# A change to a kernel

A Trainium2 kernel in raw Bass. Each change is traced through the code before it is run; then its result is given, and at the end why.

## The inputs

The reference program's inputs, by name, type and shape:

~~~text
x: float32 [32, 96, 48, 48]
L0_conv_in_proj_w: float32 [96, 96]
L0_conv_in_proj_b: float32 [96]
L0_conv_skip_w: float32 [1, 1, 5]
L0_conv_skip_b: float32 [1]
L0_conv_conv2d_w: float32 [96, 1, 3, 3]
L0_conv_conv2d_b: float32 [96]
L0_conv_local_w: float32 [96, 1, 3, 3]
L0_conv_local_b: float32 [96]
L0_conv_bn_gamma: float32 [96]
L0_conv_bn_beta: float32 [96]
L0_conv_x_proj_w: float32 [2, 38, 96]
L0_conv_dt_projs_w: float32 [2, 96, 6]
L0_conv_dt_projs_b: float32 [2, 96]
L0_conv_A_logs: float32 [192, 16]
L0_conv_Ds: float32 [192]
L0_conv_norm_gamma: float32 [96]
L0_conv_norm_beta: float32 [96]
L0_conv_out_proj_w: float32 [96, 96]
L0_conv_out_proj_b: float32 [96]
L0_ffn_W1: float32 [384, 96]
L0_ffn_b1: float32 [384]
L0_ffn_W2: float32 [96, 384]
L0_ffn_b2: float32 [96]
L1_conv_weight: float32 [96, 96, 3, 3]
L1_conv_bias: float32 [96]
L1_conv_offset_w: float32 [18, 96, 3, 3]
L1_conv_offset_b: float32 [18]
L1_conv_mask_w: float32 [9, 96, 3, 3]
L1_conv_mask_b: float32 [9]
L1_ffn_W1: float32 [384, 96]
L1_ffn_b1: float32 [384]
L1_ffn_W2: float32 [96, 384]
L1_ffn_b2: float32 [96]
~~~

## The kernel

This version passes the check below. Parts that the changes do not touch are left out, as marked.

~~~python
import numpy as np
import concourse.bass as bass
from concourse import mybir
from contextlib import ExitStack
F32 = mybir.dt.float32
BF16 = mybir.dt.bfloat16
F16 = mybir.dt.float16
FP8 = mybir.dt.float8e5
I32 = mybir.dt.int32
ALU = mybir.AluOpType
ACT = mybir.ActivationFunctionType
AX = mybir.AxisListType
IMAGES, C, H, W = 32, 96, 48, 48
L = H * W
PH, PW = H + 2, W + 2
CH = 8 * W
NCH = L // CH
P = 128
NT = L // P
K, N, DTR = 2, 16, 6
SC = 2 * CH
NSC = L // SC
HID = 4 * C
NHID = HID // P
TAPS = 9
CENTRE = (H // 2) * W + W // 2
MAGIC = 1.5 * 2.0 ** 23
LOG_MAX = 78.28
# ... lines 29 to 34 stand in the diff
    c = {}
    c["ident"] = np.eye(P, dtype=np.float32)
    c["centring"] = (np.eye(C) - 1.0 / C).astype(np.float32)
    c["mean"] = np.full((C, C), 1.0 / C, np.float32)
    c["ones"] = np.ones((P, P), np.float32)
    j, i = np.meshgrid(np.arange(P), np.arange(P), indexing="ij")
    c["before"] = (j < i).astype(np.float32)
# ... lines 42 to 52 left out
    c["border"] = np.ones((1, PH, PW), np.float32)
    c["border"][:, 0] = c["border"][:, -1] = 0
# ... lines 55 to 60 stand in the diff
    return ap.rearrange("p (u v) -> p u v", v=CH)
def build_program(nc, I, out, B=IMAGES):
    with ExitStack() as top:
        def sbt(ctx, name, shape, dt=F32):
            return ctx.enter_context(nc.sbuf_tensor(name, shape, dt))
        def sems(ctx, *names):
            got = {n: ctx.enter_context(nc.semaphore(n)) for n in names}
            return got
        ps = top.enter_context(nc.psum_tensor("ps", [P, 8, 512], F32))
        sorted_dram = nc.dram_tensor("sorted_rows", [L, C], F32, kind="Internal").ap()
        yrows_dram = nc.dram_tensor("scan_rows", [L, C], F32, kind="Internal").ap()
        local_dram = nc.dram_tensor("local_all", [B, C, L], F32, kind="Internal").ap()
        c_dram = nc.dram_tensor("c_rows", [2, N, SC], F32, kind="Internal").ap()
        mamba_dram = nc.dram_tensor("mamba_all", [B, C, L], F32, kind="Internal").ap()
# ... lines 75 to 89 stand in the diff
        b2h = [sb(f"b2h{i}", [C, 1], FP8) for i in range(2)]
        zsum = sb("zsum", [C, B])
        gate = sb("gate", [C, B])
        stats = sb("stats", [C, B * NCH, 6])
        bn_scale = sb("bn_scale", [C, 1])
# ... lines 95 to 106 stand in the diff
        COL = {n: i for i, n in enumerate(
            ["conv_b", "local_b", "bn_g", "bn_b", "dt_b0", "dt_b1", "ds0", "ds1", "n_g", "n_b", "out_b", "skip_b",
             "def_b", "ds"])}
        col = {n: cols[:, i:i + 1] for n, i in COL.items()}
        skip_w = cols[:, 20:25]
        conv_w = cols[:, 30:39]
        local_w = cols[:, 40:49]
# ... lines 114 to 138 left out
        with ExitStack() as ctx:
            aug = sbt(ctx, "aug", [C, C + 1])
            scaled = sbt(ctx, "scaled", [C, TAPS, C + 1])
            shifts = sbt(ctx, "shifts", [C, 5, C])
            pickf = sbt(ctx, "pickf", [C, NG, P])
# ... lines 144 to 161 stand in the diff
                def _(sp):
                    for dst, name in loads:
                        sp.dma_start(flat(dst), I[name]).then_inc(S["w_loaded"], 16)
                    for j, g, k in spread:
                        src = I["a_log"][g * GS:(g + 1) * GS, k * N + j:(k + 1) * N:NG]
                        sp.dma_start(a_log[j * GS:(j + 1) * GS, k, :, g], src, allow_slow_non_contiguous=True).then_inc(S["w_loaded"], 16)
                @block.tensor
                def _(pe):
                    pe.wait_ge(S["w_loaded"], 16 * (len(loads) + len(spread)))
                    pe.wait_ge(S["w_scaled"], 1)
                    for t in range(TAPS):
                        m = pe.transpose(ps[0:C + 1, t // 4, (t % 4) * C:(t % 4 + 1) * C], scaled[:, t, :], ident[0:C, 0:C])
                    m.then_inc(S["w_turned"], 1)
                    for k in range(K):
                        m = pe.matmul(ps[0:C, 4 + k, 0:C], xp_dt[:, k, :], dt_w[:, k, :], start=True, stop=True)
                    m.then_inc(S["w_dtprod"], 1)
                @block.scalar
                def _(act):
                    act.wait_ge(S["w_loaded"], 16 * (len(loads) + len(spread)))
                    act.wait_ge(S["w_cap"], 1)
# ... lines 182 to 187 stand in the diff
                    act.activation(pick[:], pickf[:], ACT.Copy)
# ... lines 189 to 201 stand in the diff
                    dve.wait_ge(S["w_loaded"], 16 * (len(loads) + len(spread)))
                    dve.tensor_scalar(a_log[:], a_log[:], LOG_MAX, None, ALU.min).then_inc(S["w_cap"], 1)
                    for t in range(TAPS):
# ... lines 205 to 211 stand in the diff
                                                 in1=band[:], op0=ALU.mult, op1=ALU.add).then_inc(S["w_band"], 1)
                    dve.tensor_tensor(col["ds"], col["ds0"], col["ds1"], ALU.add)
                    dve.tensor_scalar(col["n_g"], col["n_g"], -0.5 / C, None, ALU.mult)
                    for i in range(2):
                        dve.tensor_copy(b1h[i][:], b1f[i][:], saturate=False)
                        dve.tensor_copy(b2h[i][:], b2f[i][:], saturate=False).then_inc(S["w_dve"], 1)
                    dve.wait_ge(S["w_dve"], 2)
# ... lines 219 to 222 left out
        with ExitStack() as loop:
            M = pass_one_memory(sbt, loop)
            S = sems(loop, "n_x", "n_ctr", "n_sq", "n_var", "n_inv", "n_xn", "n_conv", "n_silu", "n_pad", "a_step", "v_step",
# ... lines 226 to 230 left out
                     *[f"s_dtr{g}" for g in range(CG)], *[f"s_dxr{g}" for g in range(CG)],
                     *[f"s_crep{i}" for i in range(CRING)],
                     "s_breps", "s_decay", "s_carried", "s_drive", "s_scanned", "s_weighted",
                     "s_added", "s_y", "s_yturned", "s_yrows", "s_ystored",
# ... lines 235 to 241 stand in the diff
                        mamba=mamba_dram, c=c_dram)
            with ExitStack() as ctx:
                F = sems(top, "f_border")
                with nc.Block() as block:
                    @block.sync
                    def _(sp):
                        sp.dma_start(M["xn"][C:C + 1].rearrange("p a b -> p (a b)"), I["border"]).then_inc(F["f_border"], 16)
# ... lines 249 to 266 left out
            if B - 3 >= LAPS:
                with nc.Fori(0, (B - 3) // LAPS, hint_back_edge=True) as group:
                    image = LAPS * group + alone
# ... lines 270 to 273 left out
        with ExitStack() as ctx:
# ... lines 275 to 278 left out
            S = sems(top, "m_mv", "m_dev", "m_inv", "m_scale", "m_prod", "m_z", "m_zs", "m_max", "m_diff", "m_exp",
                     "m_sum", "m_mean")
            tmp = sbt(ctx, "tmp_bn", [C, 2])
            with nc.Block() as block:
                @block.vector
                def _(dve):
                    dve.bn_aggr(mv[:], stats[:].rearrange("p a b -> p (a b)")).then_inc(S["m_mv"], 1)
                    dve.tensor_scalar(zsum[:], zsum[:], 1.0 / L, None, ALU.mult).then_inc(S["m_mean"], 1)
# ... lines 287 to 289 left out
                    dve.tensor_tensor(bn_scale[:], tmp[:, 0:1], col["bn_g"], ALU.mult).then_inc(S["m_scale"], 1)
                    dve.wait_ge(S["m_scale"], 1)
                    dve.tensor_tensor(tmp[:, 1:2], mv[:, 0:1], bn_scale[:], ALU.mult).then_inc(S["m_prod"], 1)
# ... lines 293 to 303 left out
                def _(act):
                    act.wait_ge(S["m_mv"], 1)
                    act.activation(tmp[:, 0:1], mv[:, 1:2], ACT.Sqrt, bias=eps5[0:C]).then_inc(S["m_dev"], 1)
# ... lines 307 to 313 left out
                    pe.matmul(ps[0:C, 0, 0:B], band[:], zsum[:], start=True, stop=True).then_inc(S["m_z"], 1)
            nc.all_engine_barrier()
# ... lines 316 to 322 stand in the diff
            names = ("p_local", "p_mamba", "p_x", "p_silu", "p_gate", "p_mix", "p_proj", "p_x1", "p_ctr1", "p_sq1", "p_var1", "p_rs1",
                     "p_xq1", "p_hid", "p_rnd", "p_bias", "p_quant", "p_lin1", "p_yr1", "p_yb1", "p_x2",
# ... lines 325 to 329 left out
            S = sems(loop, *names)
            got = [S[f"p_got{i}"] for i in range(GRING)]
            own = [s for s in S.values() if s not in got]
            with ExitStack() as ctx:
                Z = sems(top, "z_set", "z_done")
                zero_rows = sbt(ctx, "zero_rows", [PH, CORNERS * C])
                with nc.Block() as block:
                    @block.vector
# ... lines 338 to 343 stand in the diff
                    @block.sync
                    def _(sp):
                        sp.wait_ge(Z["z_set"], 3)
                        for table in tables:
                            for r in range(PH):
# ... lines 349 to 355 stand in the diff
                                     allow_slow_non_contiguous=True).then_inc(Z["z_done"], 16)
# ... lines 357 to 363 stand in the diff
            pass_two(nc, ps, S, M, weights, dram, B + 3, lambda r: 0 <= r - 2 < B,
                     lambda r: r - 2)
            clear(own, got)
Q = K * NSC
NG, CG = 4, 3
GS = C // CG
ROUND = NG * CG
STEPS = Q * ROUND
HC = 4
# ... lines 373 to 396 left out
def pass_one_memory(sbt, ctx):
    b = lambda name, shape, dt=F32: sbt(ctx, name, shape, dt)
# ... lines 399 to 405 stand in the diff
        rank_o=b("rank_o", [P, NT], I32), rank_s=b("rank_s", [P, NT], I32), rank_e=b("rank_e", [P, NT], I32),
        xs=b("xs", [C, L]), y=b("y", [C, L]),
        mag=b("mag", [C, SC]), one_e=b("one_e", [C, SC]), rel=b("rel", [C, SC]), rest=b("rest", [C, SC]),
        bq=b("bq", [C, 2, SC], BF16), cq=b("cq", [2 * N, SC]),
        dtr=b("dtr", [P, 2, CG, SC]), dxr=b("dxr", [P, 2, CG, SC]), crep=b("crep", [P, CRING, SC]),
        decay=b("decay", [P, 3, SC]), h=b("h", [P, HR, SC]), hc=b("hc", [P, HC, SC]), carry=b("carry", [P, 2, ROUND]))
def pass_one(nc, ps, S, M, Wt, dram, e_image, s_image, o_image, n_image, laps):
# ... lines 413 to 415 left out
    BY, BS, BV = 0, 6, 7
    col, ident = Wt["col"], Wt["ident"]
    x, xn, xpad, sim, rows, unit = (M[n] for n in ("x", "xn", "xpad", "sim", "rows", "unit"))
    inv, newton, squares = (M["work"][:, i, :] for i in range(3))
    eout = (M["eout"][:], M["work"][:, 0:2, :].rearrange("p a b -> p (a b)"))
# ... lines 421 to 425 left out
    dtr, dxr, crep, decay, h, hc = (M[n] for n in ("dtr", "dxr", "crep", "decay", "h", "hc"))
    chunk = lambda c: slice(c * CH, (c + 1) * CH)
    third = lambda c: slice(c * SC, (c + 1) * SC)
    flat = ps[:].rearrange("p b c -> p (b c)")
    def wide(first, parts, n=SC):
        return flat[0:parts, first * 512:first * 512 + n]
    pieces = [(0, 512), (512, SC)]
    def direction(q):
        q = q % Q
        return q // NSC, (q % NSC if q < NSC else NSC - 1 - q % NSC)
# ... lines 436 to 457 left out
    each.update(o_rows=NCH + 1, n_x=16, s_rows=16, s_ystored=16 * len(backs), s_y=Q, s_dtx=R, s_relu=R, s_r1=R,
                o_stored=16 * NCH, o_scatter=16 * NT, e_gather=16 * NT, e_saved0=32, e_saved1=16)
    def past(name):
        return lap[0] * each[name]
    def before(q):
# ... lines 463 to 476 left out
    def bank_of(kind, i):
        return 2 + 2 * (use[lap[0], kind, i] % 2)
    def wait_free(pe, kind, i):
# ... lines 480 to 482 left out
        i, kind, n = order_of_use[at - 2]
        name = {"dt": "s_relu", "bc": "s_r1", "step": "s_scanned", "back": "s_yrows", "eback": "e_out",
                "seq": "s_xs"}[kind]
        pe.wait_ge(S[name], each[name] * i + (rounds.index(n) if kind in ("dt", "bc") else n) + 1)
# ... lines 487 to 494 left out
    with nc.Block() as block:
        @block.sync
        def _(sp):
            def spread(q, src, rep, done):
                for g in range(CG):
                    for j in range(NG):
                        sp.dma_start(rep[j * GS:(j + 1) * GS, q % 2, g, :],
                                     src[g * GS:(g + 1) * GS, :]).then_inc(S[f"{done}{g}"], 16)
            def spread_steps(q):
                sp.wait_ge(S["s_sum"], before(q) + 1)
# ... lines 505 to 507 left out
                sp.wait_ge(S["s_dtx"], before(q) + 1)
                spread(q, mag, dxr, "s_dxr")
            def spread_c(g):
# ... lines 511 to 513 left out
                if g >= CRING:
                    sp.wait_ge(S["s_weighted"], CG * (g - CRING + 1))
# ... lines 516 to 519 left out
            def store_c(q):
                sp.wait_ge(S["s_cq"], before(q) + 1)
# ... lines 522 to 568 left out
        def _(pe):
            def steps_of(q):
                wait_free(pe, "dt", q)
                if q == Q:
                    pe.wait_ge(S["s_xs"], past("s_xs") + 1)
# ... lines 574 to 586 stand in the diff
                if not E or i:
                    pe.wait_ge(S["s_y"], past("s_y") + i - E + NSC + 1)
# ... lines 589 to 612 left out
            def replicate(s):
                q, ng, cg = cut(s)
# ... lines 615 to 617 left out
                for a, b in pieces:
                    m = pe.matmul(wide(bank_of("step", s), P)[:, a:b], Wt["pick"][:, ng, :], bq[:, q % 2, a:b],
                                  start=True, stop=True)
                m.then_inc(S["s_breps"], 1)
            def add_state(v):
                q, ng, cg = cut(v)
                pe.wait_ge(S["s_weighted"], v + 1)
# ... lines 625 to 631 stand in the diff
                c, part = sub_chunk(s, NORM, 3)
                if c is not None and part == 0:
                    if c == 0:
                        pe.wait_ge(S["n_x"], past("n_x") + 16)
                        if E:
                            pe.wait_ge(S["e_saved1"], past("e_saved1") + 16)
                        if O:
# ... lines 639 to 649 stand in the diff
                        pe.wait_ge(S["n_xn"], past("n_xn") + min(c + 2, NCH))
                        if c >= 1:
                            pe.wait_ge(S["n_silu"], past("n_silu") + c)
# ... lines 653 to 659 stand in the diff
                        m.then_inc(S["n_conv"], 1)
            def order(s):
# ... lines 662 to 697 left out
            def local_conv(s):
                c, part = sub_chunk(s, LOCAL, LPARTS)
                if c is not None and part < LPARTS - 1:
                    if part == 0 and c >= 1:
                        pe.wait_ge(S["o_local"], past("o_local") + c)
                    elif part == 0 and lap[0]:
# ... lines 704 to 710 stand in the diff
                        m.then_inc(S["o_lconv"], 1)
# ... lines 712 to 735 left out
        def _(act):
            act.preload_act_table_set("natural_log_exp_and_others")
            steps = [0]
            def magnitude(q):
# ... lines 740 to 745 left out
                act.activation(mag[:], wide(bank_of("dt", q), C), ACT.Abs, bias=bias).then_inc(S["s_abs"], 1)
# ... lines 747 to 749 left out
                act.activation(rel[:], wide(bank_of("dt", q), C), ACT.Relu, bias=bias).then_inc(S["s_relu"], 1)
# ... lines 751 to 755 left out
                act.activation(one_e[:], mag[:], ACT.Identity, bias=Wt["ones"][0:C, 0:1]).then_inc(S["s_one"], 1)
            def logarithm(q):
                act.wait_ge(S["s_err"], before(q) + 1)
                act.activation(one_e[:], one_e[:], ACT.Ln).then_inc(S["s_log"], 1)
            def inputs(q):
# ... lines 761 to 766 left out
                act.activation(bq[:, q % 2, :], wide(bank_of("bc", q), C), ACT.Copy).then_inc(S["s_hi"], 1)
                act.activation(cq[:], wide(bank_of("bc", q), 2 * N), ACT.Copy).then_inc(S["s_cq"], 1)
            def middle(q):
                act.wait_ge(S["s_r1"], before(q) + 1)
                act.activation(bq[32:64, q % 2, :], rest[32:64, :], ACT.Copy)
                act.activation(bq[64:96, q % 2, :], rest[64:96, :], ACT.Copy).then_inc(S["s_mid"], 1)
            def lower(q):
                act.wait_ge(S["s_r2"], before(q) + 1)
                act.activation(bq[64:96, q % 2, :], rest[64:96, :], ACT.Copy).then_inc(S["s_lo"], 1)
            def rows_of(i):
# ... lines 777 to 783 left out
                act.activation(srows[:, TPS * c + 5, :], at[:, 512:512 + C], ACT.Copy).then_inc(S["s_yrows"], 1)
            def sequence(i):
# ... lines 786 to 789 left out
                act.activation(xs[:, third(i)], wide(bank_of("seq", i), C), ACT.Copy).then_inc(S["s_xs"], 1)
            def decays(s):
                q, ng, cg = cut(s)
                if ng == 0 and (q >= 1 or lap[0]):
                    act.wait_ge(S[f"s_dtr{cg}"], 16 * NG * (R * lap[0] + q))
                if past("s_scanned") + s >= 3:
                    act.wait_ge(S["s_scanned"], past("s_scanned") + s - 2)
                act.activation(decay[:, s % 3, :], dtr[:, q % 2, cg, :], ACT.Exp,
                               scale=Wt["a_neg"][:, direction(q)[0], ng, cg:cg + 1]).then_inc(S["s_decay"], 1)
# ... lines 799 to 925 left out
        def _(dve):
# ... lines 927 to 936 left out
                dve.tensor_tensor(rest[:], wide(bank_of("bc", q), C), bq[:, q % 2, :],
                                  ALU.subtract).then_inc(S["s_r1"], 1)
            def drives(s):
                q, ng, cg = cut(s)
# ... lines 941 to 945 left out
            def recurrence(v):
                q, ng, cg = cut(v)
# ... lines 948 to 954 left out
                first = 0.0
                if q % NSC:
                    dve.wait_ge(S["s_carried"], kept_until(v - ROUND))
                    first = carry[:, (q - 1) % 2, v % ROUND:v % ROUND + 1]
# ... lines 959 to 967 left out
                    dve.scalar_tensor_tensor(out=y[:, part], in0=xs[:, part], scalar=col["ds"],
                                             in1=wide(BY, C), op0=ALU.mult, op1=ALU.add).then_inc(S["s_y"], 1)
# ... lines 970 to 1081 left out
        def _(pool):
# ... lines 1083 to 1090 left out
            def step_inputs(q):
                pool.wait_ge(S["s_sum"], before(q) + 1)
                pool.tensor_tensor(mag[:], rel[:], xs[:, span(q)], ALU.mult).then_inc(S["s_dtx"], 1)
            def remainder_low(q):
                pool.wait_ge(S["s_mid"], before(q) + 1)
# ... lines 1096 to 1107 left out
            def ties(s):
                t, _ = sub_chunk(s, O_CMP, 1, NT)
                if t is not None:
# ... lines 1111 to 1119 left out
                    pool.tensor_scalar(M["same"][:], sim[:, t * P:(t + 1) * P], M["dist"][:, t:t + 1], None,
                                       ALU.is_equal).then_inc(S["o_same"], 1)
                    pool.wait_ge(S["o_same"], past("o_same") + t + 1)
                    pool.tensor_tensor(M["tie"][:, t % 2, :], M["same"][:], Wt["before"][:],
                                       ALU.mult).then_inc(S["o_tie"], 1)
            def pad(s):
                c, part = sub_chunk(s, CONV + 3, 3)
                if c is not None and part == 0:
# ... lines 1128 to 1130 left out
                    pool.tensor_copy(xpad[:, 1 + 8 * c:9 + 8 * c, 1:1 + W],
                                     x[:, chunk(c)].rearrange("p (r x) -> p r x", x=W)).then_inc(S["n_pad"], 1)
# ... lines 1133 to 1144 left out
            for i, s, v in steps_of_lap():
                if O:
                    ties(s)
                if Sc:
# ... lines 1149 to 1152 left out
                    if v >= HC:
                        pool.wait_ge(S["s_added"], v - HC + 1)
                    pool.tensor_tensor(hc[:, v % HC, :], h[:, v % HR, :], crep[:, g % CRING, :],
                                       ALU.mult).then_inc(S["s_weighted"], 1)
# ... lines 1157 to 1178 left out
NPT = L // PT
ROWT = CH // PT
SPLIT = 4
WTILES = 12
def pass_two_memory(sbt, ctx):
# ... lines 1184 to 1190 stand in the diff
        h16=b("h16", [P, 2, NHID, CH], F16), r16=b("r16", [P, 2, NHID, CH], F16), hq=b("hq", [P, 2, NHID, CH], FP8),
        y16=b("y16", [C, 2, CH], F16), z16=b("z16", [C, 2, CH], F16),
# ... lines 1193 to 1196 left out
        G=b("G", [P, GRING, TAPS, CORNERS * C]), cols=b("cols_t", [C, 2, TAPS, CH]), x3=b("x3", [C, L]))
def pass_two(nc, ps, S, M, Wt, dram, stages, has, image):
# ... lines 1199 to 1201 left out
    BM, BN, BV, BH, BT, BW = 0, 1, 2, 3, 5, 7
    col, ident = Wt["col"], Wt["ident"]
    part = lambda c: slice(c * CH, (c + 1) * CH)
    h16, r16, hq, y16, z16 = M["h16"], M["r16"], M["hq"], M["y16"], M["z16"]
# ... lines 1206 to 1215 left out
    def of_e(w):
        r, c = divmod(w - 2, NCH)
        return (r, c) if has(r) else None
# ... lines 1219 to 1246 left out
    def slot(g):
        return g % GRING
# ... lines 1249 to 1254 left out
    KIND = {"c": 0, "e": 1}
# ... lines 1256 to 1259 left out
    def positions(dve, first, last, idx, wts, splits):
# ... lines 1261 to 1279 left out
        dve.tensor_scalar(idx[:, r], up[:, 0], float(PW + 1), None, ALU.add).then_inc(S["p_idx"], 1)
# ... lines 1281 to 1287 left out
    with nc.Block() as block:
        @block.sync
        def _(sp):
            outs = stored = 0
            for w in range(PERIODS):
                c, d, f, n = of_c(w), of_d(w), of_f(w), next_one(w)
                if w % NCH == LASTP - 1 and n is not None:
                    if c is not None:
                        sp.wait_ge(S["p_mix"], nth(of_c, w) + 1)
                    sp.dma_start(M["local"][:], dram["local"][image(n)]).then_inc(S["p_local"], 16)
                    if c is not None:
                        sp.wait_ge(S["p_proj"], nth(of_c, w) + 1)
                    sp.dma_start(M["mix"][:], dram["mamba"][image(n)]).then_inc(S["p_mamba"], 16)
# ... lines 1301 to 1312 left out
                if f is not None:
# ... lines 1314 to 1316 left out
                    sp.dma_start(dram["out"][image(f[0])][:, part(f[1])], M["x3"][:, part(f[1])]).then_inc(S["p_out"], 16)
                    outs += 1
                if w % NCH == LASTP - 1 and n is not None:
                    if c is not None:
                        sp.wait_ge(S["p_x2"], nth(of_c, w) + 1)
                    sp.dma_start(M["x_t"][:], dram["x"][image(n)]).then_inc(S["p_x"], 16)
# ... lines 1323 to 1327 left out
        def _(pool):
            for g in issued:
# ... lines 1330 to 1337 left out
                for k in range(TAPS):
                    pool.indirect_dma_start(M["G"][:, slot(g), k, :], None, table(r),
                                            bass.IndirectOffsetOnAxis(M["idx"][side(r)][:, t, k:k + 1], 0)
                                            ).then_inc(S[f"p_got{slot(g)}"], 16)
# ... lines 1342 to 1346 left out
        def _(pe):
            def turn_samples(t, part):
                n = 3 * turned_before(t) + part
                if t >= 1:
                    pe.wait_ge(S["p_prod"], 2 * nth(of_tile, t - 1) + min(part, 1) + 1)
# ... lines 1352 to 1358 stand in the diff
                pe.wait_ge(S["p_cols"], 3 * (turned_before(TILES * w) + 1))
                if nth(of_e, w):
                    pe.wait_ge(S["p_xq3"], nth(of_e, w))
                if of_d(w) is not None:
                    pe.wait_ge(S["p_row"], nth(of_d, w) + 1)
# ... lines 1364 to 1381 stand in the diff
                    pe.wait_ge(S[ready], n + 1)
                for j in range(half * NHID // 2, (half + 1) * NHID // 2):
                    u = NHID * i + j
# ... lines 1385 to 1388 left out
            def second(kind, w, w2, done):
# ... lines 1390 to 1396 stand in the diff
                c, d, e, f = of_c(w), of_d(w), of_e(w), of_f(w)
                q = of_q(w) if 6 <= u < 11 else None
                nc_, nd, ne, nf, nq = nth(of_c, w), nth(of_d, w), nth(of_e, w), nth(of_f, w), nth(of_q, w)
# ... lines 1400 to 1404 left out
                if u == 0 and f is not None:
# ... lines 1406 to 1409 left out
                    second("e", w - 1, Wt["w2q"][1], "p_lin3")
                if u == 1 and c is not None:
                    pe.wait_ge(S["p_mix"], nc_ + 1)
                    if w % NCH == LASTP:
# ... lines 1414 to 1420 stand in the diff
                    if ne:
# ... lines 1422 to 1424 left out
                    for r in range(ROWT):
                        m = pe.transpose(ps[0:PT, BN, r * C:(r + 1) * C], M["xflat"][:, r * PT:(r + 1) * PT],
# ... lines 1427 to 1482 left out
        def _(act):
            act.preload_act_table_set("natural_log_exp_and_others")
            def columns(t, third):
# ... lines 1486 to 1489 left out
                if v % TILES == 0 and third == 0 and in_stages(of_e, w):
                    act.wait_ge(S["p_conv"], nth(of_e, w) + 1)
                k = min(4, TAPS - 4 * third)
                act.activation(M["cols"][:, e % 2, 4 * third:4 * third + k, (v % TILES) * P:(v % TILES + 1) * P],
                               ps[0:C, BT + n % 2, 0:k * P].rearrange("p (a b) -> p a b", b=P),
                               ACT.Copy).then_inc(S["p_cols"], 1)
            def square(n, c, bank, sq):
                act.wait_ge(S["p_ctr" + n], c + 1)
                act.activation(sq[:], ps[0:C, bank, 0:CH], ACT.Square).then_inc(S["p_sq" + n], 1)
            def inverse(n, c, rs, eps):
                act.wait_ge(S["p_var" + n], c + 1)
                act.activation(rs[:], ps[0:C, BV, 0:CH], ACT.Ln, bias=eps[0:C]).then_inc(S["p_step"], 1)
# ... lines 1502 to 1504 left out
            def rounded(kind, w, half):
                i = turn[kind, w]
                for j in range(half * NHID // 2, (half + 1) * NHID // 2):
                    act.wait_ge(S["p_hid"], NHID * i + j + 1)
                    act.activation(h16[:, KIND[kind], j, :], ps[:, BH + (NHID * i + j) % 2, 0:CH],
                                   ACT.Copy).then_inc(S["p_rnd"], 1)
            def quantized(kind, w):
                act.wait_ge(S["p_bias"], turn[kind, w] + 1)
# ... lines 1513 to 1516 left out
            for w, u in places:
# ... lines 1518 to 1559 left out
                if u == 8 and c is not None:
                    act.wait_ge(S["p_lin1"], nc_ + 1)
                    act.activation(y16[:, 0, :], ps[0:C, BV, 0:CH], ACT.Copy).then_inc(S["p_yr1"], 1)
# ... lines 1563 to 1570 left out
                if w % NCH == LASTP - 1 and u == 11 and next_one(w) is not None:
                    act.wait_ge(S["p_local"], 16 * (next_before(w) + 1))
                    act.activation(M["local"][:], M["local"][:], ACT.Silu, bias=Wt["bn_shift"][:],
                                   scale=Wt["bn_scale"][:]).then_inc(S["p_silu"], 1)
                    act.preload_act_table_set("natural_log_exp_and_others")
        @block.vector
        def _(dve):
# ... lines 1578 to 1584 left out
            def multiply(g, half):
                r, t = of_tile(g)
                at = 2 * nth(of_tile, g) + half
                if half == 0 and g >= AHEAD:
                    dve.wait_ge(S[f"p_got{slot(g)}"], 16 * TAPS * landed(g))
# ... lines 1590 to 1597 left out
                dve.tensor_tensor(acc[:, 0:n], rows[:, :, 0], by[:, :, 0:1].to_broadcast([P, n, C]),
                                  ALU.mult).then_inc(S["p_half"], 1)
                dve.tensor_tensor(rows[:, :, 1:], rows[:, :, 1:],
                                  by[:, :, 1:].unsqueeze(3).to_broadcast([P, n, CORNERS - 1, C]),
                                  ALU.mult).then_inc(S["p_mul"], 1)
# ... lines 1603 to 1613 left out
            def take(w):
                r, c = of_e(w)
                dve.wait_ge(S["p_conv"], nth(of_e, w) + 1)
# ... lines 1617 to 1620 left out
            def normalize(n, c, bank, rs, dst, done, **cast):
                dve.wait_ge(S["p_rs" + n], c + 1)
                dve.tensor_tensor(dst[:], ps[0:C, bank, 0:CH], rs[:], ALU.mult, **cast).then_inc(S[done], 1)
            def biased(kind, w, b1):
                dve.wait_ge(S["p_rnd"], NHID * (turn[kind, w] + 1))
                if turn_before(kind, w):
                    dve.wait_ge(S["p_quant"], NHID * turn_before(kind, w))
# ... lines 1628 to 1636 left out
            for w, u in places:
                c, d, e, f = of_c(w), of_d(w), of_e(w), of_f(w)
                nc_, nd, ne, nf = nth(of_c, w), nth(of_d, w), nth(of_e, w), nth(of_f, w)
                k, p = divmod(w, NCH)
                t, sub = TILES * w + u // SUBS, u % SUBS
# ... lines 1642 to 1648 stand in the diff
                        dve.wait_ge(S["p_pad"], nd)
                        dve.wait_ge(S["p_turn"], nd)
                    if in_stages(of_c, w - 1):
                        dve.wait_ge(S["p_rs2"], nc_)
                    dve.tensor_tensor(M["xflat"][:], ps[0:C, BM, 0:CH], M["rs"][:], ALU.mult).then_inc(S["p_xn"], 1)
# ... lines 1654 to 1657 left out
                    dve.tensor_tensor(M["mix"][:, part(c[1])], M["mix"][:, part(c[1])], M["local"][:, part(c[1])],
                                      ALU.add).then_inc(S["p_mix"], 1)
# ... lines 1660 to 1689 left out
def lay_out(inputs):
# ... lines 1691 to 1704 left out
    cols = np.zeros((C, 64), np.float32)
    ds = g[z + "Ds"].reshape(K, C)
# ... lines 1707 to 1724 left out
def kernel(**inputs):
# ... lines 1726 to 1729 left out
    I = {k: nc.dram_tensor(f"in_{k}", v.shape, mybir.dt.from_np(v.dtype), kind="ExternalInput").ap()
# ... lines 1731 to 1735 left out
~~~

## The check

Each version is built for the chip and then run in the instruction-level simulator with its race detector on. The run must end, and the outputs must be finite and agree with the reference within bounds. A version can fail by a data race, a semaphore race, a deadlock, NaN or inf, wrong values, a read of memory that it has not written, or a refusal by the build. The simulator fills memory that was never written with NaN and refuses most reads of bytes that still belong to an earlier tile.

## Change 1, to the kernel above

~~~diff
--- before.py
+++ after.py
@@ -29,6 +29,7 @@
 GRING = 4
 AHEAD = 2
 CORNERS = 4
+PAD = P - C
 TABLES = 3
 LAPS = 14
 def shape_constants():
@@ -55,6 +56,8 @@
     c["border"][:, :, 0] = c["border"][:, :, -1] = 0
     c["border"] = c["border"].reshape(1, PH * PW)
     return c
+def widened(w, k=0):
+    return w[:, k * C:k * C + P]
 def banks(ps, first, parts, n):
     return ps[0:parts, first:first + n // CH, 0:CH]
 def halves(ap):
@@ -75,15 +78,15 @@
         tables = [nc.dram_tensor(f"corners_{i}", [PH * PW, CORNERS * C], F32, kind="Internal").ap() for i in range(TABLES)]
         sb = lambda name, shape, dt=F32: sbt(top, name, shape, dt)
         ident = sb("ident", [P, P])
-        centring = sb("centring", [C, C])
-        mean = sb("mean", [C, C])
+        norms = sb("norms", [C, 2 * C + PAD])
+        centring, mean = norms[:, 0:C], norms[:, C:2 * C]
         eps6 = sb("eps6", [P, 1])
         eps5 = sb("eps5", [P, 1])
         w_out = sb("w_out", [C, C])
         cols = sb("cols", [C, 64])
         band = sb("band", [C, C])
         w1q = [sb(f"w1q{i}", [C, HID], FP8) for i in range(2)]
-        w2q = [sb(f"w2q{i}", [P, NHID, C], FP8) for i in range(2)]
+        w2q = [sb(f"w2q{i}", [P, NHID * C + PAD], FP8) for i in range(2)]
         b1q = [sb(f"b1q{i}", [P, NHID]) for i in range(2)]
         b2q = [sb(f"b2q{i}", [C, 1]) for i in range(2)]
         b1h = [sb(f"b1h{i}", [P, NHID], FP8) for i in range(2)]
@@ -95,12 +98,11 @@
         bn_shift = sb("bn_shift", [C, 1])
         early = top.enter_context(ExitStack())
         first = lambda name, shape, dt=F32: sbt(early, name, shape, dt)
-        w_dt = first("w_dt", [C, K, C])
-        w_bc = first("w_bc", [C, K, C])
         pick = first("pick", [C, NG, P], BF16)
-        sel = first("sel", [P, CG, C])
-        w_conv = first("w_conv", [C + 1, TAPS, C])
-        w_local = first("w_local", [C, TAPS, C])
+        sel = first("sel", [P, CG * C + PAD])
+        mats = first("mats", [C + 1, 2 * (K + TAPS) * C + PAD])
+        w_dt, w_bc = mats[0:C], mats[0:C, K * C:]
+        w_conv, w_local = mats[:, 2 * K * C:], mats[0:C, (2 * K + TAPS) * C:]
         a_neg = first("a_neg", [P, K, NG, CG])
         before = first("before", [P, P])
         ones = first("ones", [P, P])
@@ -144,18 +146,18 @@
             xp_dt = sbt(ctx, "xp_dt", [DTR, K, C])
             dt_w = sbt(ctx, "dt_w", [DTR, K, C])
             w1f = [sbt(ctx, f"w1f{i}", [C, HID]) for i in range(2)]
-            w2f = [sbt(ctx, f"w2f{i}", [P, NHID, C]) for i in range(2)]
+            w2f = [sbt(ctx, f"w2f{i}", [P, NHID * C + PAD]) for i in range(2)]
             b1f = [sbt(ctx, f"b1f{i}", [P, NHID]) for i in range(2)]
             b2f = [sbt(ctx, f"b2f{i}", [C, 1]) for i in range(2)]
             a_log = sbt(ctx, "a_log", [P, K, NG, CG])
-            S = sems(top, "w_loaded", "w_scaled", "w_turned", "w_act", "w_dve", "w_dtprod", "w_band", "w_cap")
-            loads = [(ident, "ident"), (centring, "centring"), (mean, "mean"), (w_out, "w_out"), (w_bc, "w_bc"),
+            S = sems(top, "w_loaded", "w_scaled", "w_turned", "w_act", "w_dve", "w_dtprod", "w_band", "w_cap", "w_pad")
+            loads = [(ident, "ident"), (centring, "centring"), (mean, "mean"), (w_out, "w_out"), (w_bc[:, 0:K * C], "w_bc"),
                      (pickf, "pick"), (aug, "w_in"), (cols, "cols"),
                      (before, "before"), (ones, "ones"), (shifts, "shifts"), (xp_dt, "xp_dt"), (dt_w, "dt_w"),
-                     (sel, "sel")]
+                     (sel[:, 0:CG * C], "sel")]
             spread = [(j, g, k) for j in range(NG) for g in range(CG) for k in range(K)]
             for i in range(2):
-                loads += [(w1f[i], f"w1_{i}"), (w2f[i], f"w2_{i}"), (b1f[i], f"b1_{i}"), (b2f[i], f"b2_{i}")]
+                loads += [(w1f[i], f"w1_{i}"), (w2f[i][:, 0:NHID * C], f"w2_{i}"), (b1f[i], f"b1_{i}"), (b2f[i], f"b2_{i}")]
             flat = lambda t: t[:] if len(t.shape) == 2 else t[:].rearrange("p a b -> p (a b)")
             with nc.Block() as block:
                 @block.sync
@@ -182,6 +184,7 @@
                     act.activation(a_neg[:], a_log[:], ACT.Exp).then_inc(S["w_act"], 1)
                     act.wait_ge(S["w_act"], 1)
                     act.mul(a_neg[:], a_neg[:], -1.0)
+                    act.wait_ge(S["w_pad"], 1)
                     for i in range(2):
                         act.activation(w1q[i][:], w1f[i][:], ACT.Copy, saturate=False)
                         act.activation(w2q[i][:], w2f[i][:], ACT.Copy, saturate=False)
@@ -189,13 +192,16 @@
                     act.wait_ge(S["w_turned"], 1)
                     for g in range(3):
                         n = min(4, TAPS - 4 * g)
-                        act.activation(w_conv[:, 4 * g:4 * g + n, :],
-                                       ps[0:C + 1, g, 0:n * C].rearrange("p (a b) -> p a b", b=C), ACT.Copy)
+                        act.activation(w_conv[:, 4 * g * C:(4 * g + n) * C], ps[0:C + 1, g, 0:n * C], ACT.Copy)
                     act.wait_ge(S["w_dtprod"], 1)
                     for k in range(K):
-                        act.activation(w_dt[:, k, :], ps[0:C, 4 + k, 0:C], ACT.Copy)
+                        act.activation(w_dt[:, k * C:(k + 1) * C], ps[0:C, 4 + k, 0:C], ACT.Copy)
                 @block.vector
                 def _(dve):
+                    for w in (norms, sel, mats, *w2f):
+                        m = dve.memset(w[:, w.shape[1] - PAD:], 0.0)
+                    m = dve.memset(mats[C:C + 1, (2 * K + TAPS) * C:2 * (K + TAPS) * C], 0.0)
+                    m.then_inc(S["w_pad"], 1)
                     dve.memset(eps6[:], 1e-6)
                     dve.memset(eps5[:], 1e-5)
                     dve.memset(band[:], 0.0).then_inc(S["w_band"], 1)
@@ -205,7 +211,7 @@
                         m = dve.tensor_scalar(scaled[:, t, :], aug[:], conv_w[:, t:t + 1], None, ALU.mult)
                     m.then_inc(S["w_scaled"], 1)
                     for t in range(TAPS):
-                        dve.tensor_scalar(w_local[:, t, :], ident[0:C, 0:C], local_w[:, t:t + 1], None, ALU.mult)
+                        dve.tensor_scalar(w_local[:, t * C:(t + 1) * C], ident[0:C, 0:C], local_w[:, t:t + 1], None, ALU.mult)
                     for k in range(5):
                         dve.wait_ge(S["w_band"], k + 1)
                         dve.scalar_tensor_tensor(out=band[:], in0=shifts[:, k, :], scalar=skip_w[:, k:k + 1],
@@ -235,7 +241,7 @@
                      "e_gather", "e_sq", "e_var", "e_root", "e_inv", "e_norm", "e_back", "e_out", "e_saved0", "e_saved1", "r_kept")
             dma = [S["o_scatter"], S["e_gather"]]
             own = [s for s in S.values() if s not in dma]
-            weights = dict(ident=ident, centring=centring, mean=mean, ones=ones, before=before, w_conv=w_conv,
+            weights = dict(ident=ident, centring=centring, norms=norms, ones=ones, before=before, w_conv=w_conv,
                            w_local=w_local, w_bc=w_bc, w_dt=w_dt, pick=pick, sel=sel, col=col, a_neg=a_neg, eps5=eps5,
                            eps6=eps6, zsum=zsum, stats=stats)
             dram = dict(x=I["x"], sorted=sorted_dram, yrows=yrows_dram, local=local_dram,
@@ -316,7 +322,7 @@
         early.close()
         with ExitStack() as loop:
             M = pass_two_memory(sbt, loop)
-            w_def = sbt(loop, "w_def", [C, TAPS, C])
+            w_def = sbt(loop, "w_def", [C, TAPS * C + PAD])
             w_off = sbt(loop, "w_off", [C, TAPS, GS])
             off_bias = sbt(loop, "off_bias", [C, 1])
             sel_off = sbt(loop, "sel_off", [C, 3 * TAPS])
@@ -338,6 +344,8 @@
                     def _(dve):
                         dve.memset(w_off[:], 0.0).then_inc(Z["z_set"], 1)
                         dve.memset(off_bias[:], 0.0).then_inc(Z["z_set"], 1)
+                        dve.memset(w_def[:, TAPS * C:], 0.0)
+                        dve.memset(M["wg"][:, C:], 0.0)
                         dve.memset(zero_rows[:], 0.0).then_inc(Z["z_set"], 1)
                         dve.memset(M["xn"][:, 0:PH:PH - 1, :], 0.0)
                         dve.memset(M["xn"][:, 1:PH - 1, 0:PW:PW - 1], 0.0)
@@ -349,7 +357,7 @@
                                 sp.dma_start(table[r * PW:(r + 1) * PW], zero_rows[:]).then_inc(Z["z_done"], 16)
                         sp.dma_start(M["base"][:, 0].rearrange("p a b -> p (a b)"), I["base_y"]).then_inc(Z["z_done"], 16)
                         sp.dma_start(M["base"][:, 1].rearrange("p a b -> p (a b)"), I["base_x"]).then_inc(Z["z_done"], 16)
-                        sp.dma_start(flat(w_def), I["w_def"]).then_inc(Z["z_done"], 16)
+                        sp.dma_start(w_def[:, 0:TAPS * C], I["w_def"]).then_inc(Z["z_done"], 16)
                         sp.dma_start(w_off[:, :, 0:3 * TAPS],
                                      I["w_off"].rearrange("c (k o) -> c k o", o=3 * TAPS)).then_inc(Z["z_done"], 16)
                         sp.dma_start(off_bias[0:3 * TAPS], I["cols"][0:3 * TAPS, 50:51],
@@ -357,7 +365,7 @@
                         sp.dma_start(sel_off[:], I["sel_off"]).then_inc(Z["z_done"], 16)
                         sp.wait_ge(Z["z_done"], 16 * (TABLES * PH + 6))
                 nc.all_engine_barrier()
-            weights = dict(ident=ident, centring=centring, mean=mean, eps5=eps5, eps6=eps6, w_out=w_out, gate=gate,
+            weights = dict(ident=ident, centring=centring, norms=norms, eps5=eps5, eps6=eps6, w_out=w_out, gate=gate,
                            bn_scale=bn_scale, bn_shift=bn_shift, col=col, w1q=w1q, w2q=w2q, b1q=b1q, b2q=b2q,
                            w_off=w_off, off_bias=off_bias, sel_off=sel_off, w_def=w_def)
             dram = dict(x=I["x"], local=local_dram, mamba=mamba_dram, tables=tables, out=out)
@@ -399,7 +407,7 @@
     return dict(
         x=b("x_in", [C, L]), xn=b("xnp", [P, PH, PW]), xpad=b("xcp", [C, PH, PW]), sim=b("sim", [P, L]),
         rows=b("rows", [P, NT + 1, C]), unit=b("unit", [P, NT + 1, C]), cmp=b("cmp", [P, 2, L], BF16),
-        tie=b("tie", [P, 2, P], BF16), same=b("same", [P, P]), one=b("one", [P, 1], BF16), work=b("work", [C, 3, CH]), local=b("local_c", [C, 2, CH]), eout=b("eout", [C, SC]),
+        tie=b("tie", [P, 2, P], BF16), same=b("same", [P, P], BF16), one=b("one", [P, 1], BF16), work=b("work", [C, 3, CH]), local=b("local_c", [C, 2, CH]), eout=b("eout", [C, SC]),
         zpart=b("zpart", [C, NCH]), rlen=b("rlen", [P, NT + 1]), flag=b("flag", [P, NT + 1]), dist=b("dist", [P, NT]),
         not_after=b("not_after", [P, NT]), var_y=b("var_y", [P, NT]),
         inv_y=b("inv_y", [P, NT]), sq_y=b("sq_y", [P, NT]), root_y=b("root_y", [P, NT]),
@@ -574,13 +582,13 @@
                 elif q == 1 and lap[0]:
                     pe.wait_ge(S["s_xs"], past("s_xs"))
                 for a, b in pieces:
-                    m = pe.matmul(wide(bank_of("dt", q), C)[:, a:b], Wt["w_dt"][:, direction(q)[0], :],
+                    m = pe.matmul(wide(bank_of("dt", q), P)[:, a:b], widened(Wt["w_dt"], direction(q)[0]),
                                   xs[:, span(q)][:, a:b], start=True, stop=True)
                 m.then_inc(S["s_dt"], 1)
             def inputs_of(q):
                 wait_free(pe, "bc", q)
                 for a, b in pieces:
-                    m = pe.matmul(wide(bank_of("bc", q), C)[:, a:b], Wt["w_bc"][:, direction(q)[0], :],
+                    m = pe.matmul(wide(bank_of("bc", q), P)[:, a:b], widened(Wt["w_bc"], direction(q)[0]),
                                   xs[:, span(q)][:, a:b], start=True, stop=True)
                 m.then_inc(S["s_bc"], 1)
             def turn_back(i):
@@ -625,7 +633,7 @@
                 if v % ROUND == 0 and q:
                     pe.wait_ge(S["s_y"], q)
                 for a, b in pieces:
-                    m = pe.matmul(wide(BY, C)[:, a:b], Wt["sel"][:, cg, :], hc[:, v % HC, a:b],
+                    m = pe.matmul(wide(BY, P)[:, a:b], widened(Wt["sel"], cg), hc[:, v % HC, a:b],
                                   start=(v % ROUND == 0), stop=(v % ROUND == ROUND - 1))
                 m.then_inc(S["s_added"], 1)
             def normalise(s):
@@ -639,11 +647,11 @@
                             pe.wait_ge(S["o_rank"], past("o_rank") + 1)
                     else:
                         pe.wait_ge(S["n_xn"], past("n_xn") + c)
-                    pe.matmul(ps[0:C, BS, 0:CH], Wt["centring"][:], x[:, chunk(c)],
+                    pe.matmul(ps[:, BS, 0:CH], widened(Wt["norms"]), x[:, chunk(c)],
                               start=True, stop=True).then_inc(S["n_ctr"], 1)
                 if c is not None and part == 1:
                     pe.wait_ge(S["n_sq"], past("n_sq") + c + 1)
-                    pe.matmul(ps[0:C, BS, 0:CH], Wt["mean"][:], squares, start=True, stop=True).then_inc(S["n_var"], 1)
+                    pe.matmul(ps[:, BS, 0:CH], widened(Wt["norms"], 1), squares, start=True, stop=True).then_inc(S["n_var"], 1)
                 c, part = sub_chunk(s, CONV, 3)
                 if c is not None:
                     if part == 0:
@@ -653,7 +661,7 @@
                         elif O:
                             pe.wait_ge(S["o_local"], past("o_local") + NCH)
                     for t in range(3 * part, 3 * part + 3):
-                        m = pe.matmul(ps[0:C, BV, 0:CH], Wt["w_conv"][:, t, :],
+                        m = pe.matmul(ps[:, BV, 0:CH], widened(Wt["w_conv"], t),
                                       xn[0:C + 1, 8 * c + t // 3:8 * c + t // 3 + 8, t % 3:t % 3 + W],
                                       start=(t == 0), stop=(t == TAPS - 1))
                     if part == 2:
@@ -704,7 +712,7 @@
                         pe.wait_ge(S["n_pad"], past("n_pad"))
                         pe.wait_ge(S["n_silu"], past("n_silu"))
                     for t in range(LTAPS * part, min(LTAPS * part + LTAPS, TAPS)):
-                        m = pe.matmul(ps[0:C, BV, 0:CH], Wt["w_local"][:, t, :],
+                        m = pe.matmul(ps[:, BV, 0:CH], widened(Wt["w_local"], t),
                                       xpad[:, 8 * c + t // 3:8 * c + t // 3 + 8, t % 3:t % 3 + W],
                                       start=(t == 0), stop=(t == TAPS - 1))
                     if part == LPARTS - 2:
@@ -1184,7 +1192,7 @@
     b = lambda name, shape, dt=F32: sbt(ctx, name, shape, dt)
     return dict(
         x2=[b("x2_0", [C, L]), b("x2_1", [C, L])], x_t=b("x_t", [C, L]), local=b("local_t", [C, L]),
-        mix=b("mix", [C, L]), wg=b("wg", [C, C]), xn=b("xn2", [C, PH, PW]), xflat=b("xflat", [C, CH]),
+        mix=b("mix", [C, L]), wg=b("wg", [C, P]), xn=b("xn2", [C, PH, PW]), xflat=b("xflat", [C, CH]),
         offc=b("offc", [C, CH]), prow=b("prow", [PT, 2, ROWT, C]), offs=b("offs", [P, NT, 3 * TAPS]),
         sq=b("sq", [C, CH]), rs=b("rs", [C, CH]), sq3=b("sq3", [C, CH]), rs3=b("rs3", [C, CH]),
         xq=b("xq", [C, CH], FP8), xq3=b("xq3", [C, CH], FP8),
@@ -1352,7 +1360,7 @@
                 if n >= 2:
                     pe.wait_ge(S["p_cols"], n - 1)
                 for k in range(4 * part, min(4 * part + 4, TAPS)):
-                    m = pe.transpose(ps[0:C, BT + n % 2, (k % 4) * P:(k % 4 + 1) * P], M["G"][:, slot(t - 1), k, 0:C],
+                    m = pe.transpose(ps[:, BT + n % 2, (k % 4) * P:(k % 4 + 1) * P], M["G"][:, slot(t - 1), k, 0:P],
                                      ident[:])
                 m.then_inc(S["p_tturn"], 1)
             def convolve(w):
@@ -1364,18 +1372,18 @@
                 if split_before(w):
                     pe.wait_ge(S["p_osplit"], split_before(w))
                 for k in range(TAPS):
-                    m = pe.matmul(ps[0:C, BN, 0:CH], Wt["w_def"][:, k, :], M["cols"][:, of_e(w)[1] % 2, k, :],
+                    m = pe.matmul(ps[:, BN, 0:CH], widened(Wt["w_def"], k), M["cols"][:, of_e(w)[1] % 2, k, :],
                                   start=(k == 0), stop=(k == TAPS - 1))
                 m.then_inc(S["p_conv"], 1)
             def norm(n, ready, count, src, bank):
                 pe.wait_ge(S[ready], count)
-                pe.matmul(ps[0:C, bank, 0:CH], Wt["centring"][:], src, start=True, stop=True).then_inc(S["p_ctr" + n], 1)
+                pe.matmul(ps[:, bank, 0:CH], widened(Wt["norms"]), src, start=True, stop=True).then_inc(S["p_ctr" + n], 1)
             def variance(n, c, sq, *before):
                 pe.wait_ge(S["p_sq" + n], c + 1)
                 for name, count in before:
                     if count > 0:
                         pe.wait_ge(S[name], count)
-                pe.matmul(ps[0:C, BV, 0:CH], Wt["mean"][:], sq[:], start=True, stop=True).then_inc(S["p_var" + n], 1)
+                pe.matmul(ps[:, BV, 0:CH], widened(Wt["norms"], 1), sq[:], start=True, stop=True).then_inc(S["p_var" + n], 1)
             def hidden(kind, w, xq, w1, ready, n, half):
                 i = turn[kind, w]
                 if half == 0:
@@ -1390,7 +1398,7 @@
                 if w >= 0:
                     pe.wait_ge(S["p_quant"], NHID * (turn[kind, w] + 1))
                 for j in range(NHID):
-                    m = pe.matmul(ps[0:C, BV, 0:CH], w2[:, j, :], hq[:, KIND[kind], j, :], start=(j == 0),
+                    m = pe.matmul(ps[:, BV, 0:CH], widened(w2, j), hq[:, KIND[kind], j, :], start=(j == 0),
                                   stop=(j == NHID - 1))
                 m.then_inc(S[done], 1)
             for w, u in places:
@@ -1414,7 +1422,7 @@
                         pe.wait_ge(S["p_gate"], next_before(w) + 1)
                     if d is not None:
                         pe.wait_ge(S["p_xn"], nd + 1)
-                    pe.matmul(ps[0:C, BM, 0:CH], M["wg"][:], M["mix"][:, part(c[1])], start=True,
+                    pe.matmul(ps[:, BM, 0:CH], M["wg"][:], M["mix"][:, part(c[1])], start=True,
                               stop=True).then_inc(S["p_proj"], 1)
                 if u == 1 and d is not None:
                     pe.wait_ge(S["p_xn"], nd + 1)
@@ -1642,7 +1650,7 @@
                 if p == LASTP and u == 0 and has(k + 2):
                     if nc_:
                         dve.wait_ge(S["p_proj"], nc_)
-                    dve.tensor_scalar(M["wg"][:], Wt["w_out"][:], Wt["gate"][:, bass.ds(image(k + 2), 1)], None,
+                    dve.tensor_scalar(M["wg"][:, 0:C], Wt["w_out"][:], Wt["gate"][:, bass.ds(image(k + 2), 1)], None,
                                       ALU.mult).then_inc(S["p_gate"], 1)
                 if u == 0 and d is not None:
                     if nd:
~~~

### Trace

**Step 1. Hunks in order.**
- `PAD = P - C` is 32. `widened(w, k)` is `w[:, k*96 : k*96+128]`.
- `norms` is [96, 224], with `centring` and `mean` as views. Each `w2q` is [128, 320].
- `w_dt`, `w_bc`, `w_conv` and `w_local` become views of `mats` [97, 2144]. `sel` is [128, 320].
- Setup: `w2f` widened, `w_pad` added, loads narrowed, ACT and DVE writes re-indexed, DVE memsets added.
- Weight dicts: `norms` replaces `mean`.
- Pass two: `w_def` is [96, 896], `wg` is [96, 128], and two memsets are added.
- `same` becomes BF16.
- PE: dt, bc, `BY`, `BS`, `BV`, `BN`, `BM`, `BT` outputs grow from 96 to 128 partitions. The sample transposes read `0:P` of `G`.
- DVE writes `wg[:, 0:C]`.

**Step 2. Do the widened slices stay in bounds?**
- `norms`: k=0 reads 0:128, k=1 reads 96:224, width 224.
- `sel`: cg=2 reads 192:320, width 320.
- `w2q`: j=2 reads 192:320, width 3*96+32 = 320.
- `w_def`: k=8 reads 768:896, width 896.
- `mats` bases: `w_dt` 0, `w_bc` 192, `w_conv` 384, `w_local` 1248. `w_local` with t=8 ends at 1248+768+128 = 2144, the exact width.

Every last block fits.

**Step 3. Is every byte in those slices written?**
- `w_dt` k=1 spills onto columns 192:224, loaded by `(w_bc[:, 0:K * C], "w_bc")`.
- `w_bc` k=1 covers 288:416 and spills onto 384:416 of `w_conv`, written by ACT from PSUM.
- `w_conv` t=8 covers 1152:1280 over 97 rows. Rows 0:96 of 1248:1280 come from the DVE `w_local` loop, which writes only `ident[0:C, 0:C]` rows. Row 96 would be NaN, but `dve.memset(mats[C:C + 1, (2 * K + TAPS) * C:2 * (K + TAPS) * C], 0.0)` writes 1248:2112 of that row.
- `w_local` t=8 spills onto 2112:2144, which the loop memset covers.
- The pads of `norms`, `sel` and both `w2f` are memset in the same loop.

**Step 4. Does the setup order these writes?** ACT reads all 320 columns of `w2f`. The DMA part is ordered by `w_loaded`, the pad by `act.wait_ge(S["w_pad"], 1)`. The increment is on the last memset. The Trainium skill states that VectorE's queue is strict FIFO, and the same block counts nine `scaled` writes by one increment on the last. The memsets stand first in the DVE stream, before any wait, so ACT's wait cannot block them; `w_cap` comes later from the same stream. The memset ranges and the DMA ranges share no bytes. The four views are written on disjoint columns: ACT 0:192 and 384:1248, DMA 192:384, DVE 1248:2112. The ACT write `w_conv[:, 4*g*C:(4*g+n)*C]` is [97, n*96], matching its PSUM source. These writes finish in the setup block, ahead of pass one, as the old separate tensors' writes did.

**Step 5. Are the handles legal?** `flat(dst)` takes `t[:]` for two dims, and all narrowed loads are two-dimensional. `mats[0:C]` is sliced again by `widened`, giving [96, 128]. The row-96 memset starts on partition 96. Stationary 128 columns and output 128 partitions are the array's full width. Whether a left-out line still uses `Wt["mean"]` or a three-dimensional index of a renamed weight is not shown.

**Step 6. Pass-one PSUM: does quadrant 3 now meet anyone?** `wide(bank_of(...), P)` for dt and bc uses banks 2 to 5, as "step" does already with P rows, and `wait_free` orders reuse by bank. `BY` spans bank 0 and 256 columns of bank 1, accumulated from v%12==0 to 11, and restarted after `s_y`. The start flag clears the quadrants written, now four, all of which the group's later matmuls rewrite. `BS` and `BV` keep columns 0:384. Any [128, ...] user of those columns already overlapped partitions 0:96 and needed the existing waits, such as `o_rank` or `o_local`. Only an access confined to partitions 96 to 127 would be new, and no printed line has one. The readers still take `0:C`.

**Step 7. Pass-two PSUM.** `BN` (bank 1) is shared with `ps[0:PT, BN, ...]`; `convolve` waits `p_row` when that stage is live, and that wait covers the full drain of the bank. `BV` (bank 2) and `BM` (bank 0) add rows only. `BT` alternates banks 5 and 6, and the wait `p_cols` at n-1 covers the reader two uses back. Reading 0:C leaves the extra rows unread.

**Step 8. The transposes now read another corner: is it ordered?** `M["G"][:, slot(t - 1), k, 0:P]` takes 96 values of corner 0 and 32 of corner 1. DVE rewrites corner 1 in `rows[:, :, 1:] ... p_mul`. Part 0 reads taps 0 to 3 after `p_prod` reaches 2m+1; parts 1 and 2 read taps 4 to 7 and 8 after 2m+2. With `SPLIT = 4`, half 0 would be taps 0 to 3, so half 1's product touches other taps. The multiply precedes the sum that posts `p_prod`, on one FIFO engine; the sum itself (lines 1603 to 1613) is left out. Refilling the slot replaces whole 384-value rows, so the guard that protected corner 0 of tap k covers corner 1 of it too; that Pool wait is also left out. All four corners are gathered and multiplied already, so the 32 extra values are written. The shape is in [128,128], out [128,128] with `ident[:]`.

**Step 9. `wg`, `w_def`, `z_set`.** `dve.memset(M["wg"][:, C:], 0.0)` and the `w_def` pad precede the `zero_rows` memset, so `z_set` still reaches 3 as awaited. `nc.all_engine_barrier()` precedes the loop. The gate write stays [96, 96], equal to `w_out`. It is ordered by `p_proj` before and `p_gate` after, and the pad is never rewritten by a printed line.

**Step 10. BF16 `same`.** `is_equal` gives 0 or 1, exact in BF16, and its product with `before` goes to BF16 `tie`. No value changes.

**Step 11. Space.** Pass one adds 128 (`norms`) + 64 (`w2q`) + 128 (`sel`) + 128 (`mats`) bytes and returns 256 from `same`: net 192. Pass two adds 128 + 64 + 128 + 128 = 448. Neither total can be formed from the printed lines; shrinking `same` hints that room is tight.

**Step 12. Weighing.** No printed line yields a fault. The riskiest new access is the transposes' read of corner 1, closed by `pe.wait_ge(S["p_prod"], 2 * nth(of_tile, t - 1) + min(part, 1) + 1)`. Second is row 96 of `w_conv`'s last block, closed by the row memset. The remaining doubts are an unseen use of a renamed weight and the SBUF total. The forecast is that the version passes.

Verdict before the run: it passes the check (chance of passing: 85 in 100).

### Result

The version passed the check. It also gave the right result on a Trainium2 chip.

## Why change 1 passed

A near version failed with a data race:

~~~text
RaceCondition: Single-core race (core 0)
WRITE(mats) without proper synchronization with prior op WRITE(mats) which is DVE instruction #3, but this WRITE is only synchronized with DVE instructions through #0.
Prior Instruction I-137 : DVE Memset out=[dt.float32@mats_set+2112:[[2144, 97], [1, 32]]] mode=Const constant=0 
Current Instruction I-140 : DVE Memset out=[dt.float32@mats_set+207072:[[2144, 1], [1, 896]]] mode=Const constant=0  update:S[w_pad]++1
~~~

From that version to this one:

~~~diff
--- before.py
+++ after.py
@@ -201,5 +201,5 @@
                     for w in (norms, sel, mats, *w2f):
                         m = dve.memset(w[:, w.shape[1] - PAD:], 0.0)
-                    m = dve.memset(mats[C:C + 1, (2 * K + TAPS) * C:], 0.0)
+                    m = dve.memset(mats[C:C + 1, (2 * K + TAPS) * C:2 * (K + TAPS) * C], 0.0)
                     m.then_inc(S["w_pad"], 1)
                     dve.memset(eps6[:], 1e-6)
~~~

`mats` is cleared in two places by the same DVE stream. The loop's `dve.memset(w[:, w.shape[1] - PAD:], 0.0)` covers columns 2112 to 2143 of all 97 rows. A second memset covers row 96 from column 1248, where `w_local`'s rows 0 to 95 leave a gap that `w_conv`'s last 128-wide block reads up to 1280.

In the near version that second memset ran to the end: 896 columns, 1248 to 2143. The message's offset 207072 is 96 * 2144 + 1248. So row 96, columns 2112 to 2143, was written by both I-137 and I-140 with no wait between them. The message gives the rule: I-140 is "only synchronized with DVE instructions through #0", while I-137 is #3. For this checker, two DVE writes of the same bytes are not ordered by standing one after the other.

The passing line stops at `2 * (K + TAPS) * C`, which is 2112. It writes 864 columns and shares no byte with the pad memset, so no order between them is needed. Row 96 stays written from column 1248 to 2143 by the two memsets together. ACT's wait on `w_pad` covers the `w2f` pads; the simulator accepted that.

Both near memsets write 0.0, so that overlap would likely leave the same bytes on a chip (not run).

The trace in hindsight. Step 3 decided the case on written bytes: it gave the row memset as 1248:2112 and the pad as 2112:2144, which recount correctly and are disjoint. But step 4 compared the memsets only with the DMA ranges, and no step asked whether two DVE memsets meet. That was the nearest danger; step 12 put the transposes' corner read first and the row memset second, for coverage only.

Step 4 leaned on the strict FIFO queue; the near message shows that queue order does not excuse overlapping DVE writes.

Step 8 rested on left-out lines for the sum and the Pool wait, steps 5 and 11 left renamed uses and space open. The pass settles those for this build and check.

To carry over. When separate weights are merged into one tensor and gaps are cleared by several memsets, compute each memset's rows and columns and check that they are disjoint, even on one engine, as well as that together they cover what is read.
